# A change to a kernel

A Trainium2 kernel in raw Bass. Each change is traced through the code before it is run; then its result is given, and at the end why.

## The reference

~~~python
import numpy as np
import jax
import jax.numpy as jnp
def _softmax(x, axis=-1):
    return jax.nn.softmax(x, axis=axis)
def _gelu(x):
    return jax.nn.gelu(x, approximate=True)
def _silu(x):
    return jax.nn.silu(x)
def _sigmoid(x):
    return jax.nn.sigmoid(x)
def _layernorm(x, axis=-1, eps=1e-05):
    m = jnp.mean(x, axis=axis, keepdims=True)
    v = jnp.var(x, axis=axis, keepdims=True)
    return (x - m) / jnp.sqrt(v + eps)
def _scatter_add(tgt, idx, src, axis=0):
    return tgt.at[idx].add(src)
def _segment_sum(src, seg, n):
    return jax.ops.segment_sum(src, seg, n)
kernel_name = 'mk_adj_preln_d1_adj_r2_28c775'
def setup_inputs(seed: int=0):
    np.random.seed(seed)
    _w = jnp.asarray
    def _rec_inputs():
        import jax
        import jax.numpy as jnp
        _gk = jax.random.key(seed)
        x = -0.000929 + 1 * jax.random.normal(jax.random.fold_in(_gk, 1), (8192, 128), jnp.float32)
        _a = jax.random.bernoulli(jax.random.fold_in(_gk, 2), 0.000976562, (8192, 8192))
        _af = _a.astype(jnp.float32)
        adj = _af
        return (x, adj)
    x, adj = _rec_inputs()
    def _L0_gnn_setup():
        import jax, jax.numpy as jnp
        import numpy as np
        N, D = (4096, 128)
        EDGE_PROB = 0.005
        COS_EPS = 1e-08
        key = jax.random.key(seed)
        kx, ka = jax.random.split(key)
        x = jax.random.normal(kx, (N, D), dtype=jnp.float32)
        adj = (jax.random.uniform(ka, (N, N)) < EDGE_PROB).astype(jnp.float32)
        return {'t': jnp.float32(0.0), 'x': x, 'adj': adj, 'alpha': jnp.float32(0.5), 'beta': jnp.float32(1.0)}
    _L0_gnn_all = _L0_gnn_setup()
    _L0_gnn_in = {k: v for k, v in _L0_gnn_all.items() if k in ('t', 'alpha', 'beta')}
    del _L0_gnn_all
    return {'x': x, 'adj': adj, 'L0_gnn_t': _L0_gnn_in['t'], 'L0_gnn_alpha': _L0_gnn_in['alpha'], 'L0_gnn_beta': _L0_gnn_in['beta']}
def reference(x, adj, L0_gnn_t, L0_gnn_alpha, L0_gnn_beta):
    import jax
    import jax.numpy as jnp
    def _L0_gnn_ref(t, x, adj, alpha, beta):
        import jax, jax.numpy as jnp
        import numpy as np
        N, D = (4096, 128)
        EDGE_PROB = 0.005
        COS_EPS = 1e-08
        deg = jnp.clip(adj.sum(axis=1), 1.0)
        dis = deg ** (-0.5)
        adj_norm = dis[:, None] * adj * dis[None, :]
        diffusion = adj_norm @ x - x
        norms = jnp.maximum(jnp.linalg.norm(x, axis=-1), COS_EPS)
        sim = x @ x.T / (norms[:, None] * norms[None, :])
        attn = jax.nn.softmax(beta * sim * adj, axis=1)
        attn = jax.lax.stop_gradient(attn)
        return diffusion + jax.nn.sigmoid(alpha) * (attn @ x - x)
    h = jnp.maximum(_layernorm(x, axis=-1), 0.0)
    x = x + _L0_gnn_ref(L0_gnn_t, h, adj, L0_gnn_alpha, L0_gnn_beta)
    return x
_drawn_inputs = setup_inputs
def setup_inputs(seed=0):
    import zlib
    import numpy as np
    out = dict(_drawn_inputs(seed))
    spreads = {}
    factors = {}
    for name, (base, spread) in spreads.items():
        noise = np.random.default_rng([zlib.crc32(name.encode()), seed]).standard_normal(out[name].shape)
        drawn = base * np.exp(spread * noise) if base else spread * noise
        out[name] = jnp.asarray(drawn.astype(out[name].dtype))
    for name, factor in factors.items():
        out[name] = (out[name] * factor).astype(out[name].dtype)
    return out
~~~

## The kernel

This version passes the check below. Parts that the changes do not touch are left out, as marked.

~~~python
import numpy as np
import concourse.bass as bass
from concourse import mybir
P = 128
LN_EPS = 1e-5
COS_EPS = 1e-8
LN_SCALE = 14 * 0.6931471805599453
def gnn_block_kernel(nc, x, adj, alpha, beta, out):
    fp32 = mybir.dt.float32
    fp16 = mybir.dt.float16
    bf16 = mybir.dt.bfloat16
    fp8 = mybir.dt.float8e4
# ... lines 13 to 15 left out
    AX = mybir.AxisListType
    N = x.shape[0]
    TILES = N // P
    CH, Q, W, C, B = 4, 4, 4, 32, 4
    PT = 8
    PW = PT * P
    HALF = 512
    PANELS = TILES // PT
    UNITS = PANELS * TILES
    CHUNKS = PANELS * CH
    BLOCKS = CHUNKS * W
    GW = 16 * P
    HS = P + 2
    XS, ES = 2, 4
# ... lines 30 to 42 stand in the diff
    ADDED = (3, 4, 5)
    RUN_OF = {k: r for r, (p, k0, k1) in enumerate(RUNS) for k in range(k0, k1)}
    SUM_UNITS = [n for n in range(8, UNITS) if n % B in (0, 3) and n != 72 or n % B == 2 and 142 <= n < 182][:8 * CHUNKS]
    DONE = [[((0, 1), False), ((2, 3), True), ((4, 5), False), ((6, 7), True)],
            [((0, 1), False), ((2, 3), True), ((4, 5), True), ((6,), False), ((7,), True)]]
    STORES = [[(0, 4), (4, 8)], [(0, 4), (4, 6), (6, 8)]]
    def slot_of(n):
        return (n + sum(1 for m in AHEAD if m <= n)) % 2
    x_v = x.rearrange("(ch q w c b) d -> ch q c w (b d)", ch=CH, q=Q, w=W, c=C, b=B)
    x_again_v = x.rearrange("(p t r) d -> p r t d", t=PT, r=P)
    out_v = out.rearrange("(p t r) d -> p r t d", t=PT, r=P)
    adj_v = adj.rearrange("(p a c) j -> p c a j", a=32, c=C)
# ... lines 55 to 60 left out
    with ctx:
# ... lines 62 to 65 left out
        def sem(name):
            return ctx.enter_context(nc.semaphore(name))
        arena = sb("arena", [P, 4 * 4096], fp32)
        uT_hi = sb("uT_hi", [P, N], fp16)
# ... lines 70 to 77 left out
        ones32 = sb("ones32", [1, P], fp32)
        same_c = sb("same_c", [P, P], fp32)
        ab_row = sb("ab_row", [1, 2], fp32)
        ab = sb("ab", [P, 2], fp32)
        ebias = sb("ebias", [P, 2], fp32)
        gate = sb("gate", [P, 1], fp32)
        gate_tmp = sb("gate_tmp", [P, 2], fp32)
        neg_1_gate = sb("neg_1_gate", [P, 1], fp32)
# ... lines 86 to 88 left out
        gz = sb("gz", [P, TILES], fp32)
        mv = sb("mv", [P, TILES, 2], fp32)
        va = sb("va", [P, TILES], fp32)
        vb = sb("vb", [P, TILES], fp32)
        vc = sb("vc", [P, TILES], fp32)
        bits_bias = sb("bits_bias", [P, 1], fp32)
        rstd = sb("rstd", [P, TILES], fp32)
        shift = sb("shift", [P, TILES], fp32)
        ssq = sb("ssq", [P, TILES], fp32)
        rnorm = sb("rnorm", [P, TILES], fp32)
        cos_ps = ps("cos_ps", [P, 2, PW], fp32)
        top_ps = ps("top_ps", [P, 4, HALF], fp32)
        ab_ps = top_ps[:, 3, 0:2]
# ... lines 102 to 105 left out
        late_ps = top_ps[:, 3, 256:512]
# ... lines 107 to 109 left out
        rows8 = [arena[:, 4096 * (3 - s):4096 * (4 - s)].bitcast(fp8).rearrange("p (a l) -> p a l", l=HALF)
# ... lines 111 to 115 left out
        x_st = asb[:, :, :].rearrange("p s d -> p (s d)")[:, P:P + N].rearrange("p (s d) -> p s d", d=P)
# ... lines 117 to 133 left out
        slot8 = [s.bitcast(fp8).rearrange("p (w i b) -> p w i b", w=W, b=B) for s in slots]
        slotw = [s.bitcast(u32) for s in slots]
        SL = len(slots)
        hp = ustage[:, 0:2 * PW].rearrange("p (k t d) -> p k t d", k=2, d=P)
        o2 = ptmp[:, :].rearrange("p (k t d) -> p k t d", k=2, d=P)
        acc2 = [cos_ps[:, :, :].rearrange("p a (t k) -> p (a t) k", k=2 * P),
                top_ps[:, :, :].rearrange("p a (t k) -> p (a t) k", k=2 * P)]
        def tile_sums(panel, t):
            return acc2[0][:, 0, :] if (panel, t) == (PANELS - 1, PT - 1) else acc2[panel % 2][:, t, :]
        consts_ready = sem("consts_ready")
        ab_loaded = sem("ab_loaded")
# ... lines 145 to 152 stand in the diff
        ln_ready = sem("ln_ready")
        relu_done = sem("relu_done")
        hvar_ready = sem("hvar_ready")
        norm_root = sem("norm_root")
        rnorm_ready = sem("rnorm_ready")
# ... lines 158 to 161 left out
        u_ready = sem("u_ready")
        u1_ready = sem("u1_ready")
        uT_done = sem("uT_done")
# ... lines 165 to 168 left out
        rows_loaded = [sem(f"rows_loaded{s}") for s in range(RS)]
# ... lines 170 to 192 left out
        base_loaded = [sem(f"base_loaded{s}") for s in range(2)]
        out_ready = sem("out_ready")
        out_stored = [sem(f"out_stored{s}") for s in range(2)]
# ... lines 196 to 220 stand in the diff
            for m in range(BLOCKS):
# ... lines 222 to 229 stand in the diff
                    h_stored(half)
                    for g in range(2):
                        for q in range(Q):
                            sp.dma_start(h_again[half][C * q:C * (q + 1), 16 * g:16 * (g + 1), :].rearrange("c (w b) d -> c w (b d)", b=B),
                                         h_v[2 * half + g, q]).then_inc(h_back[half], 16)
            sp.wait_ge(rows_summed, 8 * CHUNKS)
            for w in range(W):
                sp.wait_ge(at_stored[w], 16 * CHUNKS)
            for k in range(CHUNKS):
                if k == 1:
                    sp.wait_ge(x_done, UNITS)
                elif k == 2:
                    sp.wait_ge(elo_done, UNITS)
                elif k >= 3 and k < SL:
                    sp.wait_ge(y_scaled, 8 * (k - 2))
                if k >= SL:
                    before = k - SL
                    if before % CH == CH - 1:
                        sp.wait_ge(tiles_done, PT // 2 * (before // CH + 1))
                    else:
                        sp.wait_ge(at_used, (CH - 1) * (before // CH) + before % CH + 1)
                sp.dma_start(slotw[k % SL], at_dram[ORDER.index((k // CH, k % CH))]).then_inc(at_loaded[k % SL], 16)
        @block.gpsimd
        def _(pool):
            nc.gpsimd.memset(ones32[:, :], 1.0)
            nc.gpsimd.memset(bits_bias[:, :], 0.5 * 0.6931471805599453 * (127 - 0.045))
            nc.gpsimd.memset(h1[:, :, P:HS], 1.0)
            nc.gpsimd.memset(ident32[:, :], 0.0).then_inc(consts_ready, 1)
            pool.wait_ge(consts_ready, 1)
            nc.gpsimd.affine_select(out=ident32[:, :], in_=ident32[:, :], compare_op=ALU.not_equal, fill=1.0,
                                    base=0, pattern=[[-1, P]], channel_multiplier=1).then_inc(consts_ready, 1)
            def load_rows(k, part):
                panel, ch = ORDER[k]
# ... lines 263 to 305 stand in the diff
            def var_root(g):
# ... lines 307 to 337 stand in the diff
                if run in (0, 2, 6):
                    groups = {0: 1, 2: 2, 6: CH}[run]
                    for g in range(groups):
                        act.wait_ge(h_kept[g], 16 * Q)
                    act.wait_ge(hlo_ready, 4 * groups)
                    act.wait_ge(u_ready, 2 * groups - 1)
                t0 = panel * PT
                for k, n in ((0, 3), (1, 3), (2, 2)):
# ... lines 346 to 352 stand in the diff
                    copy_acc(run)
                act.wait_ge(x_done, n + 1)
                if n >= ES:
                    act.wait_ge(attn_done, n - ES + 1)
                nc.scalar.activation(ehi[:, n % ES, :], xm[:, n % XS, :], ACT.Exp, bias=ebias[:, 0:1],
                                     scale=ab[:, 1:2]).then_inc(ehi_done, 1)
                if n >= XS:
# ... lines 360 to 375 stand in the diff
            def load_base(panel):
                act.dma_start(hp[:, panel % 2, :, :], h_again_v[panel]).then_inc(base_loaded[panel % 2], 16)
                act.dma_start(o2[:, panel % 2, :, :], x_again_v[panel]).then_inc(base_loaded[panel % 2], 16)
            act.wait_ge(dis_ready, 1)
            for g in range(FOURS):
                if g % 8 == 0:
                    act.wait_ge(h_back[g // 8], 16 * 2 * Q)
                if g >= 4:
                    act.wait_ge(y_ready, g - 3)
                for t in range(4):
                    s = g * 4 + t
                    last = nc.scalar.activation(y32[:, g % 4, t * P:(t + 1) * P], h_again[s // 32][:, s % 32, :], ACT.Copy,
                                                scale=dis2[:, s:s + 1])
                last.then_inc(y_scaled, 1)
# ... lines 390 to 393 left out
            for panel in range(PANELS):
                for part, (t0, t1) in enumerate(STORES[panel == PANELS - 1]):
                    act.wait_ge(out_ready, 2 * panel + part + 1)
# ... lines 397 to 403 left out
        def _(dve):
            chain = [0]
            def link(ins):
                chain[0] += 1
                ins.then_inc(vec_chain, 1)
                dve.wait_ge(vec_chain, chain[0])
            def refine_root(value, root, tmp, to):
                for step in range(3):
                    link(nc.vector.scalar_tensor_tensor(out=tmp, in0=value, scalar=-0.5, in1=root, op0=ALU.mult, op1=ALU.mult))
                    link(nc.vector.tensor_tensor(tmp, tmp, root, ALU.mult))
                    last = nc.vector.scalar_tensor_tensor(out=root if step < 2 else to, in0=tmp, scalar=1.5, in1=root,
                                                          op0=ALU.add, op1=ALU.mult)
                    if step < 2:
                        link(last)
                return last
            dve.wait_ge(consts_ready, 2)
            link(nc.vector.tensor_reduce(out=same_c[:, 0:C], in_=ident32[:, :].rearrange("p (q c) -> p c q", q=Q), axis=AX.X, op=ALU.add))
# ... lines 421 to 455 stand in the diff
            def square_sums(g):
                of = slice(16 * g, 16 * (g + 1))
                halves = hstats.rearrange("p s (k m) -> p s k m", m=3)
                link(nc.vector.tensor_copy(hmeans, halves[:, :, :, 1]))
                link(nc.vector.tensor_tensor(hmeans, halves[:, :, :, 1], hmeans, ALU.mult))
# ... lines 461 to 472 stand in the diff
                    link(nc.vector.tensor_copy(near, root))
                link(nc.vector.scalar_tensor_tensor(out=tmp, in0=value, scalar=-0.5, in1=near, op0=ALU.mult, op1=ALU.mult))
                link(nc.vector.tensor_tensor(tmp, tmp, near, ALU.mult))
                last = nc.vector.scalar_tensor_tensor(out=near if step < 2 else to, in0=tmp, scalar=1.5, in1=near,
                                                      op0=ALU.add, op1=ALU.mult)
                if done is None:
                    link(last)
                else:
                    last.then_inc(done, 1)
                    dve.wait_ge(done, 1)
            def late_var(g):
                of = slice(16 * g, 16 * (g + 1))
                link(mean_var(g))
                link(nc.vector.tensor_copy(late_ps[:, 0:16], mv[:, of, 1]))
                nc.vector.tensor_scalar(va[:, of], late_ps[:, 0:16], LN_EPS, None, ALU.add).then_inc(var_ready, 1)
                dve.wait_ge(var_ready, g + 1)
            def late_scale(g, step):
                of = slice(16 * g, 16 * (g + 1))
                if step == 0:
                    dve.wait_ge(std_ready, g + 1)
                late_step(va[:, of], vb[:, of], vc[:, of], rstd[:, of], step)
            def late_shift(g):
                of = slice(16 * g, 16 * (g + 1))
# ... lines 496 to 502 stand in the diff
                    dve.wait_ge(norm_root, g + 1)
                late_step(ssq[:, of], vb[:, of], vc[:, of], rnorm[:, of], step)
            def first_unit_rows():
                dve.wait_ge(rnorm_ready, 1)
                nc.vector.tensor_tensor(unit[0], x_st[:, 0:8, :], rnorm[:, 0:8].unsqueeze(2).to_broadcast([P, 8, P]),
                                        ALU.mult).then_inc(u_ready, 1)
            def late_unit_rows(hb):
                of = slice(8 * hb, 8 * (hb + 1))
                if hb > READY:
                    dve.wait_ge(uT_done, hb)
                link(nc.vector.tensor_copy(late_ps[:, 16:24], rnorm[:, of]))
                nc.vector.tensor_tensor(unit[hb], x_st[:, of, :], late_ps[:, 16:24].unsqueeze(2).to_broadcast([P, 8, P]),
                                        ALU.mult).then_inc(u_ready, 1)
                dve.wait_ge(u_ready, hb)
# ... lines 517 to 540 stand in the diff
                    dve.wait_ge(at_stored[w], 16 * k)
                nc.vector.transpose(at_words[:, w, :].rearrange("p (a r) -> p a r", r=32),
                                    rows_words[k % RS][:, :, 32 * w:32 * (w + 1)]).then_inc(at_ready, 1)
            def sum_rows(k, part):
                if part == 0:
                    dve.wait_ge(rows_loaded[k % RS], 16 * Q * (k // RS + 1))
                of = slice(64 * (k % 4) + 8 * part, 64 * (k % 4) + 8 * (part + 1))
                nc.vector.tensor_reduce(out=pairs_ps[:, of], in_=rows_pairs[k % RS][:, 8 * part:8 * (part + 1), :],
                                        axis=AX.X, op=ALU.add).then_inc(rows_summed, 1)
            def sum_bytes(batch):
# ... lines 551 to 563 left out
                for col, part in parts:
                    last = nc.vector.tensor_reduce(out=rowsums[:, col:col + 32], in_=part, axis=AX.XY, op=ALU.add)
                last.then_inc(rowsums_ready, 1)
# ... lines 567 to 570 left out
            def add_acc(run):
# ... lines 572 to 575 left out
                for k, n in ((0, 3), (1, 3), (2, 2)):
                    of = slice(t0 + 3 * k, t0 + 3 * k + n)
                    last = nc.vector.tensor_tensor(asb[:, of, 0:P + 1], top_ps[:, k, 0:n * HS].rearrange("p (t d) -> p t d", d=HS)[:, :, 0:P + 1],
                                                   asb[:, of, 0:P + 1], ALU.add)
                last.then_inc(acc_added, 1)
            def clip_deg():
                dve.wait_ge(deg_done, 1)
                for k in range(4):
                    on = slice(C * k, C * (k + 1))
                    nc.vector.tensor_scalar(degs[on, TILES:2 * TILES], deg_ps[on, :, k],
                                            1.0 / EIGHT, 1.0, ALU.mult, ALU.max).then_inc(deg_ready, 1)
# ... lines 587 to 591 left out
            def late_dis(step):
                if step == 0:
                    dve.wait_ge(deg_root, 1)
                    dve.wait_ge(deg_in_place, Q)
                late_step(degs[:, :], dis2[:, :], small[:, :], dis2[:, :], step, dis_ready if step == 2 else None)
            def masked(n):
                m = n // B
                dve.wait_ge(at_ready, m + 1)
                dve.wait_ge(cos_done, n + 1)
                if n >= XS:
# ... lines 602 to 614 stand in the diff
                masked(n)
                for run in ADDED:
                    if n == 16 * RUNS[run][2] + LAG - 1:
                        add_acc(run)
                if n % B == 1 and n // B + 1 < BLOCKS:
                    turn(n // B + 1)
                elif n in SUM_UNITS:
                    piece = SUM_UNITS.index(n)
                    sum_rows(piece // 8, piece % 8)
                if n in XSTATS:
# ... lines 625 to 645 stand in the diff
                    sum_bytes(n // TILES - 1)
                elif n % TILES == TILES - 10 and n > 2 * TILES:
                    sum_bytes(n // TILES)
# ... lines 649 to 664 left out
            for panel in range(PANELS):
# ... lines 666 to 669 left out
                for t in range(PT):
                    u = panel * PT + t
                    last = nc.vector.scalar_tensor_tensor(out=o[:, t, :], in0=asb[:, u, 0:P], scalar=gz[:, u:u + 1],
                                                          in1=o[:, t, :], op0=ALU.mult, op1=ALU.add)
                link(last)
                for tiles, store in DONE[panel == PANELS - 1]:
                    done += 1
                    dve.wait_ge(tiles_done, done)
                    for part in range(2):
                        for t in tiles:
                            last = nc.vector.scalar_tensor_tensor(out=o[:, t, :], in0=tile_sums(panel, t)[:, part * P:(part + 1) * P],
# ... lines 681 to 685 left out
                    if store:
                        last.then_inc(out_ready, 1)
        @block.tensor
        def _(pe):
            pe.wait_ge(ab_loaded, 32)
            pe.wait_ge(consts_ready, 1)
            nc.tensor.matmul(ab_ps, ones32[0:1, :], ab_row[0:1, :], start=True, stop=True).then_inc(ab_bcast, 1)
            pe.wait_ge(consts_ready, 2)
            def transposed(hb, slot):
                if hb == 1:
                    pe.wait_ge(u1_ready, 1)
# ... lines 697 to 707 left out
            def cosines(n):
# ... lines 709 to 718 left out
                for m, (mine, src) in enumerate(((uT_hi, uT_hi), (uT_hi, uT_lo), (uT_lo, uT_hi))):
                    for q in range(2):
                        last = nc.tensor.matmul(cos_ps[:, slot_of(n), q * HALF:(q + 1) * HALF].rearrange("p (w z) -> p w z", w=W),
                                                own(mine, s), columns(src, panel, q),
                                                start=(m == 0), stop=(m == 2), skip_group_check=True)
                last.then_inc(cos_done, 1)
# ... lines 725 to 731 left out
            def degrees_to_tiles():
                pe.wait_ge(place_ready, Q)
                pe.wait_ge(deg_ready, 4)
                for b in range(B):
                    last = nc.tensor.matmul(top_ps[:, 3, 256 + TILES * b:256 + TILES * (b + 1)],
                                            place[:, b].rearrange("k q c -> k (q c)"), degs[:, TILES:2 * TILES],
                                            start=(b == 0), stop=True, skip_group_check=True)
                last.then_inc(deg_moved, 1)
            def sums(n):
# ... lines 741 to 743 left out
                first, final = n == 16 * k0, n == 16 * k1 - 1
# ... lines 745 to 757 left out
                for t in range(PT):
# ... lines 759 to 761 left out
                    nc.tensor.matmul(top_ps[:, bank, col:col + P + 1], head, h1[:, s, 0:P + 1],
                                     start=(first and t % 3 == 0), stop=final, skip_group_check=True)
                    nc.tensor.matmul(top_ps[:, bank, col:col + P], head, hlo[:, s, :],
                                     start=False, stop=final, skip_group_check=True)
# ... lines 766 to 777 stand in the diff
                    if n in AHEAD:
                        pe.wait_ge(x_done, n - 1)
                        transposed(AHEAD[n], (slot_of(n) + 1) % 2)
# ... lines 781 to 783 left out
            for k in range(CHUNKS):
# ... lines 785 to 797 left out
                if ch < CH - 1:
                    for j in range(16):
                        if panel == 0 and j % 4 == 0:
                            pe.wait_ge(y_ready, 4 * ch + j // 4 + 1)
                        for t in range(PT):
                            last = one(j, t)
                    last.then_inc(at_used, 1)
                else:
                    if panel == 0:
                        pe.wait_ge(y_ready, FOURS)
                    for tiles, _ in DONE[panel == PANELS - 1]:
                        for j in range(16):
                            for t in tiles:
                                last = one(j, t)
                        last.then_inc(tiles_done, 1)
# ... lines 813 to 828 left out
~~~

## The check

Each version is built for the chip and then run in the instruction-level simulator with its race detector on. The run must end, and the outputs must be finite and agree with the reference within bounds. A version can fail by a data race, a semaphore race, a deadlock, NaN or inf, wrong values, a read of memory that it has not written, or a refusal by the build. The simulator fills memory that was never written with NaN and refuses most reads of bytes that still belong to an earlier tile.

## Change 1, to the kernel above

~~~diff
--- before.py
+++ after.py
@@ -30,13 +30,14 @@
     HB = TILES // 8
     READY = 2
     WARM = 24
+    KEPT_WARM = 9
     LAG = 3
     RS = 3
     EIGHT = 56
     PAIR = 256 * EIGHT
     FOURS = TILES // 4
     MAGIC = 1.5 * 2.0 ** 23
-    AHEAD = {23: 2, 31: 3, 67: 4, 79: 5, 99: 6, 107: 7}
+    AHEAD = {27: 2, 31: 3, 87: 4, 91: 5, 107: 6, 111: 7}
     ORDER = [(0, 0), (1, 0), (1, 1), (2, 1), (2, 0), (0, 1), (0, 2), (0, 3), (1, 2), (1, 3), (2, 2), (2, 3)]
     ORDER += [(p, ch) for p in range(3, PANELS) for ch in range(CH)]
     RUNS = [(0, 0, 1), (1, 1, 3), (2, 3, 5), (0, 5, 8), (1, 8, 10), (2, 10, 12)] + [(p, CH * p, CH * (p + 1)) for p in range(3, PANELS)]
@@ -145,8 +146,15 @@
         ab_bcast = sem("ab_bcast")
         ab_copied = sem("ab_copied")
         alpha_exp = sem("alpha_exp")
-        scalars_ready = sem("scalars_ready")
         x_loaded = [sem(f"x_loaded{g}") for g in range(CH)]
+        rows_first = sem("rows_first")
+        means_ready = sem("means_ready")
+        centred = sem("centred")
+        root_chain = sem("root_chain")
+        rstd_ready = sem("rstd_ready")
+        first_scaled = sem("first_scaled")
+        second_scaled = sem("second_scaled")
+        uT_head = sem("uT_head")
         vec_chain = sem("vec_chain")
         var_ready = sem("var_ready")
         std_ready = sem("std_ready")
@@ -196,25 +204,30 @@
         block = ctx.enter_context(nc.Block())
         @block.sync
         def _(sp):
-            sp.dma_start(ab_row[0:1, 0:1], alpha).then_inc(ab_loaded, 16)
-            sp.dma_start(ab_row[0:1, 1:2], beta).then_inc(ab_loaded, 16)
             def load_x(g, q):
                 sp.dma_start(x_st[C * q:C * (q + 1), 16 * g:16 * (g + 1), :].rearrange("c (w b) d -> c w (b d)", b=B),
                              x_v[g, q]).then_inc(x_loaded[g], 16)
             def keep_h(g):
-                sp.wait_ge(relu_done, 16 * (g + 1))
+                if g == 0:
+                    sp.wait_ge(first_scaled, 1)
+                    sp.wait_ge(second_scaled, 8)
+                else:
+                    sp.wait_ge(relu_done, 16 * g)
                 for q in range(Q):
                     sp.dma_start(h_v[g, q], x_st[C * q:C * (q + 1), 16 * g:16 * (g + 1), :].rearrange("c (w b) d -> c w (b d)", b=B)
                                  ).then_inc(h_kept[g], 16)
-            for g in range(2):
-                load_x(g, 0)
-                load_x(g, 1)
+            load_x(0, 0)
+            load_x(0, 1)
+            sp.dma_start(ab_row[0:1, 0:1], alpha).then_inc(ab_loaded, 16)
+            sp.dma_start(ab_row[0:1, 1:2], beta).then_inc(ab_loaded, 16)
+            sp.wait_ge(x_loaded[0], 16 * Q)
+            for q in range(Q):
+                load_x(1, q)
             sp.wait_ge(rows_loaded[0], 16 * Q)
             for g in range(2, CH):
                 for q in range(Q):
                     load_x(g, q)
             keep_h(0)
-            keep_h(1)
             def h_stored(half):
                 sp.wait_ge(h_kept[2 * half], 16 * Q)
                 sp.wait_ge(h_kept[2 * half + 1], 16 * Q)
@@ -222,8 +235,8 @@
                 w = m % W
                 sp.wait_ge(at_ready, m + 1)
                 sp.dma_start(at_dram[m // W, :, 1024 * w:1024 * (w + 1)], at_words[:, w, :]).then_inc(at_stored[w], 16)
-                if m in (14, 21):
-                    keep_h(2 if m == 14 else 3)
+                if m in (6, 19, 25):
+                    keep_h({6: 1, 19: 2, 25: 3}[m])
                 if m // W in (CHUNKS - 3, CHUNKS - 2) and w == W - 1:
                     half = m // W - (CHUNKS - 3)
                     sp.wait_ge(rows_summed, 8 * (m // W + 1))
@@ -263,43 +276,70 @@
                 q = part
                 pool.dma_start(rows8[k % RS][C * q:C * (q + 1), :, :],
                                adj_v[panel][:, :, 2048 * ch + 512 * q:2048 * ch + 512 * (q + 1)]).then_inc(rows_loaded[k % RS], 16)
+            def load_first_rows(half, q, signal):
+                pool.dma_start(rows8[0][C * q:C * (q + 1), :, 256 * half:256 * (half + 1)],
+                               adj_v[0][:, :, 512 * q + 256 * half:512 * q + 256 * (half + 1)]).then_inc(signal, 16)
             pool.wait_ge(x_loaded[0], 16 * Q)
-            for k in range(RS):
-                for part in range(Q):
-                    load_rows(k, part)
+            for q in range(Q):
+                load_first_rows(0, q, rows_first)
+            for q in range(Q):
+                load_first_rows(1, q, rows_loaded[0])
+            steps = [0]
+            def link(ins):
+                steps[0] += 1
+                ins.then_inc(root_chain, 1)
+                pool.wait_ge(root_chain, steps[0])
+            def first_rstd():
+                of = slice(0, 16)
+                pool.wait_ge(std_ready, 1)
+                for step in range(3):
+                    link(nc.gpsimd.tensor_tensor(vc[:, of], va[:, of], vb[:, of], ALU.mult))
+                    link(nc.gpsimd.tensor_tensor(vc[:, of], vc[:, of], vb[:, of], ALU.mult))
+                    link(nc.gpsimd.tensor_scalar(vc[:, of], vc[:, of], -0.5, 1.5, ALU.mult, ALU.add))
+                    if step < 2:
+                        link(nc.gpsimd.tensor_tensor(vb[:, of], vb[:, of], vc[:, of], ALU.mult))
+                    else:
+                        nc.gpsimd.tensor_tensor(rstd[:, of], vb[:, of], vc[:, of], ALU.mult).then_inc(rstd_ready, 1)
+            def scale_first_half():
+                pool.wait_ge(rstd_ready, 1)
+                pool.wait_ge(u_ready, 1)
+                nc.gpsimd.tensor_tensor(x_st[:, 0:8, :], x_st[:, 0:8, :], rstd[:, 0:8].unsqueeze(2).to_broadcast([P, 8, P]),
+                                        ALU.mult).then_inc(first_scaled, 1)
+            first_rstd()
+            for q in range(Q):
+                load_rows(1, q)
+            scale_first_half()
             def tail_of_h(four):
                 tiles = slice(4 * four, 4 * (four + 1))
                 pool.wait_ge(hhi_ready, four // 2 + 1)
                 nc.gpsimd.tensor_tensor(hlo[:, tiles, :], x_st[:, tiles, :], h1[:, tiles, 0:P], ALU.subtract).then_inc(hlo_ready, 1)
-            for four in range(4):
-                tail_of_h(four)
+            tail_of_h(0)
+            tail_of_h(1)
             def rest(n):
                 pool.wait_ge(ef_done, n + 1)
                 if n >= ES:
                     pool.wait_ge(attn_done, n - ES + 1)
                 nc.gpsimd.tensor_tensor(elo[:, n % ES, :], ef[:, n % XS, :], ehi[:, n % ES, :], ALU.subtract).then_inc(elo_done, 1)
             def first_unit(k):
-                return max(16 * (k - RS) + 13, SUM_UNITS[8 * (k - RS) + 7] + 1)
-            tails = {7: 4, 9: 5, 11: 6, 13: 7, 44: 8, 47: 9, 59: 10, 62: 11, 70: 12, 73: 13, 80: 14, 83: 15}
+                return 1 if k < RS else max(16 * (k - RS) + 13, SUM_UNITS[8 * (k - RS) + 7] + 1)
+            tails = {2: 2, 4: 3, 13: 4, 15: 5, 20: 6, 23: 7, 60: 8, 63: 9, 74: 10, 77: 11, 88: 12, 91: 13, 98: 14, 101: 15}
             for n in range(UNITS):
                 rest(n)
                 if n in tails:
                     tail_of_h(tails[n])
-                for k in range(RS, CHUNKS):
+                for k in range(RS - 1, CHUNKS):
                     part, odd = divmod(n - first_unit(k), 2)
                     if 0 <= part < Q and not odd:
-                        if part == 0:
+                        if part == 0 and k >= RS:
                             pool.wait_ge(rows_summed, 8 * (k - RS + 1))
                             pool.wait_ge(at_ready, W * (k - RS + 1))
                         load_rows(k, part)
         @block.scalar
         def _(act):
-            for g in range(2):
-                for q in range(2, Q):
-                    act.dma_start(x_st[C * q:C * (q + 1), 16 * g:16 * (g + 1), :].rearrange("c (w b) d -> c w (b d)", b=B),
-                                  x_v[g, q]).then_inc(x_loaded[g], 16)
-            act.wait_ge(ab_copied, 1)
-            nc.scalar.activation(gate_tmp[:, 0:1], ab[:, 0:1], ACT.Exp, scale=-1.0).then_inc(alpha_exp, 1)
+            for q in range(2, Q):
+                act.dma_start(x_st[C * q:C * (q + 1), 0:16, :].rearrange("c (w b) d -> c w (b d)", b=B), x_v[0, q]).then_inc(x_loaded[0], 16)
+            act.wait_ge(consts_ready, 1)
+            nc.scalar.activation(gz[0:1, 0:1], ones32[0:1, 0:1], ACT.Exp)
             def rough_root(root, value):
                 half = 0.5 * 0.6931471805599453
                 return nc.scalar.activation(root, value.bitcast(mybir.dt.int32), ACT.Exp, scale=-half / 2 ** 23, bias=bits_bias[:, 0:1])
@@ -307,31 +347,50 @@
                 of = slice(16 * g, 16 * (g + 1))
                 act.wait_ge(var_ready, g + 1)
                 rough_root(vb[:, of], va[:, of]).then_inc(std_ready, 1)
+            def centred_first_half():
+                act.wait_ge(means_ready, 1)
+                for s in range(8):
+                    nc.scalar.activation(x_st[:, s, :], x_st[:, s, :], ACT.Relu, bias=shift[:, s:s + 1]).then_inc(centred, 1)
+            def scale_second_half():
+                act.wait_ge(rstd_ready, 1)
+                act.wait_ge(u1_ready, 1)
+                for s in range(8, 16):
+                    nc.scalar.activation(x_st[:, s, :], x_st[:, s, :], ACT.Copy, scale=rstd[:, s:s + 1]).then_inc(second_scaled, 1)
             def relu(g, first, last):
-                act.wait_ge(ln_ready, g + 1)
+                act.wait_ge(ln_ready, g)
                 for s in range(16 * g + first, 16 * g + last):
                     nc.scalar.activation(x_st[:, s, :], x_st[:, s, :], ACT.Relu, scale=rstd[:, s:s + 1],
                                          bias=shift[:, s:s + 1]).then_inc(relu_done, 1)
             def ssq_root(g):
                 of = slice(16 * g, 16 * (g + 1))
                 act.wait_ge(hvar_ready, g + 1)
-                rough_root(vb[:, of], ssq[:, of]).then_inc(norm_root, 1)
+                rough_root(vb[:, of] if g else vb[:, 16:32], ssq[:, of]).then_inc(norm_root, 1)
             def head_of_h(hb):
-                act.wait_ge(relu_done, 8 * (hb + 1))
+                if hb == 0:
+                    act.wait_ge(first_scaled, 1)
+                elif hb == 1:
+                    act.wait_ge(second_scaled, 8)
+                else:
+                    act.wait_ge(relu_done, 8 * (hb - 1))
                 nc.scalar.activation(h1[:, 8 * hb:8 * (hb + 1), 0:P], x_st[:, 8 * hb:8 * (hb + 1), :], ACT.Copy).then_inc(hhi_ready, 1)
             def second_unit_rows():
                 act.wait_ge(rnorm_ready, 1)
                 for s in range(8, 16):
                     last = nc.scalar.activation(unit[1][:, s - 8, :], x_st[:, s, :], ACT.Copy, scale=rnorm[:, s:s + 1])
                 last.then_inc(u1_ready, 1)
+            def copy_head(hb):
+                act.wait_ge(uT_done, hb + 1)
+                nc.scalar.activation(uT_hi[:, PW * hb:PW * (hb + 1)], cos_ps[:, hb, :], ACT.Copy).then_inc(uT_head, 1)
+            centred_first_half()
             var_root(0)
-            relu(0, 0, 16)
-            var_root(1)
             ssq_root(0)
             second_unit_rows()
+            copy_head(0)
+            copy_head(1)
             head_of_h(0)
-            head_of_h(1)
-            relu(1, 0, 16)
+            act.wait_ge(ab_copied, 1)
+            nc.scalar.activation(gate_tmp[:, 0:1], ab[:, 0:1], ACT.Exp, scale=-1.0).then_inc(alpha_exp, 1)
+            scale_second_half()
             def copy_acc(run):
                 panel, _, behind = RUNS[run]
                 act.wait_ge(attn_done, 16 * behind)
@@ -346,7 +405,8 @@
                     last = nc.scalar.activation(asb[:, t0 + 3 * k:t0 + 3 * k + n, 0:P + 1],
                                                 top_ps[:, k, 0:n * HS].rearrange("p (t d) -> p t d", d=HS)[:, :, 0:P + 1], ACT.Copy)
                 last.then_inc(acc_copied, 1)
-            act.wait_ge(scalars_ready, 1)
+            RELU1 = {4: (0, 1), 5: (1, 3), 6: (3, 4), 7: (4, 5), 8: (5, 6), 9: (6, 8), 10: (8, 9), 11: (9, 10), 12: (10, 11), 13: (11, 13),
+                     14: (13, 14), 15: (14, 15), 16: (15, 16)}
             for n in range(UNITS):
                 run = RUN_OF[(n - LAG) // 16] if n >= LAG else 0
                 if n >= 16 and n - LAG + 1 == 16 * RUNS[run][2] and run not in ADDED:
@@ -360,16 +420,18 @@
                     act.wait_ge(elo_done, n - XS + 1)
                 nc.scalar.activation(ef[:, n % XS, :], xm[:, n % XS, :], ACT.Exp, bias=ebias[:, 0:1],
                                      scale=ab[:, 1:2]).then_inc(ef_done, 1)
-                if n in (3, 5, 38, 56, 64, 76):
-                    head_of_h({3: 2, 5: 3, 38: 4, 56: 5, 64: 6, 76: 7}[n])
-                elif n in (7, 55, 87):
-                    ssq_root({7: 1, 55: 2, 87: 3}[n])
-                elif n in (17, 39):
-                    var_root({17: 2, 39: 3}[n])
-                if 25 <= n < 49 and n % 3 != 0:
-                    relu(2, (n - 25) // 3 * 2 + (n - 25) % 3, (n - 25) // 3 * 2 + (n - 25) % 3 + 1)
-                elif 52 <= n < 76 and n % 3 != 0:
-                    relu(3, (n - 52) // 3 * 2 + (n - 52) % 3, (n - 52) // 3 * 2 + (n - 52) % 3 + 1)
+                if n in (1, 11, 17, 57, 71, 85, 95):
+                    head_of_h({1: 1, 11: 2, 17: 3, 57: 4, 71: 5, 85: 6, 95: 7}[n])
+                elif n in (18, 79, 99):
+                    ssq_root({18: 1, 79: 2, 99: 3}[n])
+                if n in (1, 38, 54):
+                    var_root({1: 1, 38: 2, 54: 3}[n])
+                if n in RELU1:
+                    relu(1, *RELU1[n])
+                elif 45 <= n < 69 and n % 3 != 2:
+                    relu(2, (n - 45) // 3 * 2 + (n - 45) % 3, (n - 45) // 3 * 2 + (n - 45) % 3 + 1)
+                elif 70 <= n < 94 and n % 3 != 0:
+                    relu(3, (n - 70) // 3 * 2 + (n - 70) % 3, (n - 70) // 3 * 2 + (n - 70) % 3 + 1)
                 if n == UNITS - 4:
                     act.wait_ge(deg_in_place, Q)
                     rough_root(dis2[:, :], degs[:, :]).then_inc(deg_root, 1)
@@ -421,35 +483,44 @@
             nc.vector.tensor_copy(same_c[:, C:2 * C], same_c[:, 0:C])
             link(nc.vector.tensor_copy(same_c[:, 2 * C:3 * C], same_c[:, 0:C]))
             nc.vector.tensor_copy(same_c[:, 3 * C:4 * C], same_c[:, 0:C]).then_inc(same_ready, 1)
-            dve.wait_ge(ab_bcast, 1)
-            link(nc.vector.tensor_copy(ab[:, :], ab_ps))
-            link(nc.vector.tensor_scalar(ebias[:, 1:2], ab[:, 1:2], 0.0, -1.0, ALU.max, ALU.mult))
-            nc.vector.tensor_scalar(ebias[:, 0:1], ebias[:, 1:2], LN_SCALE, None, ALU.add).then_inc(ab_copied, 1)
-            dve.wait_ge(alpha_exp, 1)
-            link(nc.vector.tensor_scalar(gate_tmp[:, 1:2], gate_tmp[:, 0:1], 1.0, None, ALU.add))
-            link(nc.vector.reciprocal(gate[:, :], gate_tmp[:, 1:2]))
-            nc.vector.tensor_scalar(neg_1_gate[:, :], gate[:, :], -1.0, -1.0, ALU.mult, ALU.add).then_inc(scalars_ready, 1)
+            def exp_scalars():
+                dve.wait_ge(ab_bcast, 1)
+                link(nc.vector.tensor_copy(ab[:, :], ab_ps))
+                link(nc.vector.tensor_scalar(ebias[:, 1:2], ab[:, 1:2], 0.0, -1.0, ALU.max, ALU.mult))
+                nc.vector.tensor_scalar(ebias[:, 0:1], ebias[:, 1:2], LN_SCALE, None, ALU.add).then_inc(ab_copied, 1)
+            def gate_scalars():
+                dve.wait_ge(alpha_exp, 1)
+                link(nc.vector.tensor_scalar(gate_tmp[:, 1:2], gate_tmp[:, 0:1], 1.0, None, ALU.add))
+                link(nc.vector.reciprocal(gate[:, :], gate_tmp[:, 1:2]))
+                link(nc.vector.tensor_scalar(neg_1_gate[:, :], gate[:, :], -1.0, -1.0, ALU.mult, ALU.add))
             def stats_of_x(g, first, last):
                 dve.wait_ge(x_loaded[g], 16 * Q)
                 for s in range(first, last):
                     ins = nc.vector.bn_stats(out=stats[:, s, :], in_=x_st[:, 16 * g + s, :])
                 link(ins)
-            def mean_var(g):
-                for s in range(16):
+            def mean_var(g, first=0, last=16):
+                for s in range(first, last):
                     ins = nc.vector.bn_aggr(out=mv[:, 16 * g + s, :], in_=stats[:, s, :])
                 return ins
-            def early_var(g):
-                of = slice(16 * g, 16 * (g + 1))
-                link(mean_var(g))
-                nc.vector.tensor_scalar(va[:, of], mv[:, of, 1], LN_EPS, None, ALU.add).then_inc(var_ready, 1)
-            def early_shift(g):
-                of = slice(16 * g, 16 * (g + 1))
-                dve.wait_ge(std_ready, g + 1)
-                link(refine_root(va[:, of], vb[:, of], vc[:, of], rstd[:, of]))
-                nc.vector.scalar_tensor_tensor(out=shift[:, of], in0=mv[:, of, 0], scalar=-1.0, in1=rstd[:, of],
-                                               op0=ALU.mult, op1=ALU.mult).then_inc(ln_ready, 1)
+            def first_means(half):
+                of = slice(8 * half, 8 * (half + 1))
+                link(mean_var(0, 8 * half, 8 * (half + 1)))
+                minus = nc.vector.tensor_scalar(shift[:, of], mv[:, of, 0], -1.0, None, ALU.mult)
+                if half == 0:
+                    minus.then_inc(means_ready, 1)
+                else:
+                    link(minus)
+            def first_var():
+                nc.vector.tensor_scalar(va[:, 0:16], mv[:, 0:16, 1], LN_EPS, None, ALU.add).then_inc(var_ready, 1)
+            def centred_second_half():
+                for s in range(8, 16):
+                    last = nc.vector.tensor_scalar(x_st[:, s, :], x_st[:, s, :], shift[:, s:s + 1], 0.0, ALU.add, ALU.max)
+                link(last)
             def stats_of_h(g, first, last):
-                dve.wait_ge(relu_done, 16 * g + last)
+                if g:
+                    dve.wait_ge(relu_done, 16 * (g - 1) + last)
+                elif first == 0:
+                    dve.wait_ge(centred, last)
                 for s in range(first, last):
                     ins = nc.vector.bn_stats(out=hstats[:, s, :], in_=x_st[:, 16 * g + s, :])
                 link(ins)
@@ -461,12 +532,18 @@
                 link(nc.vector.scalar_tensor_tensor(out=hmeans, in0=hmeans, scalar=P / 2.0, in1=halves[:, :, :, 2],
                                                     op0=ALU.mult, op1=ALU.add))
                 link(nc.vector.tensor_reduce(out=late_ps[:, 0:16], in_=hmeans, axis=AX.X, op=ALU.add))
-                nc.vector.tensor_scalar(ssq[:, of], late_ps[:, 0:16], COS_EPS * COS_EPS, None, ALU.max).then_inc(hvar_ready, 1)
+                if g:
+                    last = nc.vector.tensor_scalar(ssq[:, of], late_ps[:, 0:16], COS_EPS * COS_EPS, None, ALU.max)
+                else:
+                    dve.wait_ge(var_ready, 1)
+                    last = nc.vector.scalar_tensor_tensor(out=ssq[:, of], in0=va[:, of], scalar=COS_EPS * COS_EPS, in1=late_ps[:, 0:16],
+                                                          op0=ALU.mult, op1=ALU.max)
+                last.then_inc(hvar_ready, 1)
                 dve.wait_ge(hvar_ready, g + 1)
-            def early_norms(g):
-                of = slice(16 * g, 16 * (g + 1))
-                dve.wait_ge(norm_root, g + 1)
-                refine_root(ssq[:, of], vb[:, of], vc[:, of], rnorm[:, of]).then_inc(rnorm_ready, 1)
+            def first_norms():
+                of, apart = slice(0, 16), slice(16, 32)
+                dve.wait_ge(norm_root, 1)
+                refine_root(ssq[:, of], vb[:, apart], vc[:, apart], rnorm[:, of]).then_inc(rnorm_ready, 1)
             def late_step(value, root, tmp, to, step, done=None):
                 near = late_ps[:, 0:value.shape[-1]]
                 if step == 0:
@@ -496,7 +573,7 @@
                 link(nc.vector.tensor_copy(late_ps[:, 0:16], rstd[:, of]))
                 nc.vector.scalar_tensor_tensor(out=shift[:, of], in0=mv[:, of, 0], scalar=-1.0, in1=late_ps[:, 0:16],
                                                op0=ALU.mult, op1=ALU.mult).then_inc(ln_ready, 1)
-                dve.wait_ge(ln_ready, g + 1)
+                dve.wait_ge(ln_ready, g)
             def late_norms(g, step):
                 of = slice(16 * g, 16 * (g + 1))
                 if step == 0:
@@ -517,24 +594,32 @@
             def copy_uT(hb, slot):
                 dve.wait_ge(uT_done, hb + 1)
                 of = slice(PW * hb, PW * (hb + 1))
-                link(nc.vector.tensor_copy(uT_hi[:, of], cos_ps[:, slot, :]))
+                if hb < READY:
+                    dve.wait_ge(uT_head, hb + 1)
+                else:
+                    link(nc.vector.tensor_copy(uT_hi[:, of], cos_ps[:, slot, :]))
                 nc.vector.tensor_tensor(uT_lo[:, of], cos_ps[:, slot, :], uT_hi[:, of], ALU.subtract).then_inc(uT_copied, 1)
-            stats_of_x(0, 0, 16)
-            early_var(0)
-            early_shift(0)
-            stats_of_x(1, 0, 16)
-            early_var(1)
-            for four in range(4):
-                stats_of_h(0, 4 * four, 4 * (four + 1))
+            for half in range(2):
+                stats_of_x(0, 8 * half, 8 * (half + 1))
+                first_means(half)
+            first_var()
+            centred_second_half()
+            dve.wait_ge(ab_bcast, 1)
+            for half in range(2):
+                stats_of_h(0, 8 * half, 8 * (half + 1))
             square_sums(0)
-            early_norms(0)
+            first_norms()
             first_unit_rows()
-            early_shift(1)
+            exp_scalars()
+            stats_of_x(1, 0, 8)
             copy_uT(0, 0)
+            stats_of_x(1, 8, 11)
             copy_uT(1, 1)
             def turn(m):
                 k, w = m // W, m % W
-                if w == 0:
+                if m == 0:
+                    dve.wait_ge(rows_first, 16 * Q)
+                elif m == 2 or k and w == 0:
                     dve.wait_ge(rows_loaded[k % RS], 16 * Q * (k // RS + 1))
                 if m >= W:
                     dve.wait_ge(x_done, B * (m - W + 1))
@@ -602,13 +687,15 @@
                     dve.wait_ge(ef_done, n - XS + 1)
                 nc.vector.tensor_tensor(xm[:, n % XS, :], cos_ps[:, slot_of(n), :], at8[:, m % W, :, n % B], ALU.mult).then_inc(x_done, 1)
             turn(0)
-            XSTATS = {6: (2, 0, 4), 7: (2, 4, 9), 8: (2, 9, 10), 9: (2, 10, 11), 11: (2, 11, 12), 12: (2, 12, 13), 13: (2, 13, 14),
-                      14: (2, 14, 16), 24: (3, 0, 1), 25: (3, 1, 2), 27: (3, 2, 3), 28: (3, 3, 4), 29: (3, 4, 5), 30: (3, 5, 6),
-                      32: (3, 6, 7), 33: (3, 7, 8), 34: (3, 8, 13), 35: (3, 13, 14), 36: (3, 14, 15), 37: (3, 15, 16)}
-            HSTATS = {0: (1, 0, 4), 2: (1, 4, 8), 3: (1, 8, 12), 4: (1, 12, 16),
-                      46: (2, 0, 5), 47: (2, 5, 6), 48: (2, 6, 7), 49: (2, 7, 8), 50: (2, 8, 13), 51: (2, 13, 14), 52: (2, 14, 15), 53: (2, 15, 16),
-                      75: (3, 0, 1), 76: (3, 1, 2), 77: (3, 2, 3), 80: (3, 3, 4), 81: (3, 4, 5), 82: (3, 5, 10),
-                      83: (3, 10, 11), 84: (3, 11, 12), 85: (3, 12, 14), 86: (3, 14, 16)}
+            XSTATS = {0: (1, 11, 16),
+                      20: (2, 0, 1), 21: (2, 1, 2), 24: (2, 2, 3), 25: (2, 3, 4), 28: (2, 4, 5), 29: (2, 5, 6), 32: (2, 6, 7), 33: (2, 7, 8),
+                      34: (2, 8, 13), 35: (2, 13, 14), 36: (2, 14, 15), 37: (2, 15, 16),
+                      46: (3, 0, 5), 47: (3, 5, 6), 48: (3, 6, 7), 49: (3, 7, 8), 50: (3, 8, 13), 51: (3, 13, 14), 52: (3, 14, 15), 53: (3, 15, 16)}
+            HSTATS = {8: (1, 0, 1), 9: (1, 1, 2), 10: (1, 2, 6), 11: (1, 6, 7), 12: (1, 7, 8), 13: (1, 8, 9), 14: (1, 9, 11), 15: (1, 11, 12),
+                      16: (1, 12, 13), 17: (1, 13, 14), 18: (1, 14, 16),
+                      62: (2, 0, 5), 66: (2, 5, 10), 67: (2, 10, 11), 68: (2, 11, 12), 69: (2, 12, 13), 71: (2, 13, 14), 72: (2, 14, 15),
+                      73: (2, 15, 16), 84: (3, 0, 1), 85: (3, 1, 2), 88: (3, 2, 3), 89: (3, 3, 4), 92: (3, 4, 5), 93: (3, 5, 6), 94: (3, 6, 11),
+                      95: (3, 11, 12), 96: (3, 12, 13), 97: (3, 13, 14), 98: (3, 14, 16)}
             for n in range(UNITS):
                 if n in AHEAD:
                     copy_uT(AHEAD[n], (slot_of(n) + 1) % 2)
@@ -625,21 +712,26 @@
                     stats_of_x(*XSTATS[n])
                 if n in HSTATS:
                     stats_of_h(*HSTATS[n])
-                if n in (15, 38):
-                    late_var(2 if n == 15 else 3)
-                elif n in (19, 20, 21, 41, 42, 43):
-                    late_scale(2 if n < 30 else 3, (n - 19) % 22)
-                elif n in (22, 45):
-                    late_shift(2 if n == 22 else 3)
-                elif n in (6, 54, 86):
-                    square_sums({6: 1, 54: 2, 86: 3}[n])
-                elif n in (10, 58, 90):
+                if n in (2, 38, 54):
+                    late_var({2: 1, 38: 2, 54: 3}[n])
+                elif n in (3, 42, 58):
                     for step in range(2):
-                        late_norms({10: 1, 58: 2, 90: 3}[n], step)
-                elif n in (14, 61, 93):
-                    late_norms({14: 1, 61: 2, 93: 3}[n], 2)
-                elif n in (18, 26, 62, 70, 94, 102):
-                    late_unit_rows({18: 2, 26: 3, 62: 4, 70: 5, 94: 6, 102: 7}[n])
+                        late_scale({3: 1, 42: 2, 58: 3}[n], step)
+                elif n in (4, 43, 59):
+                    late_scale({4: 1, 43: 2, 59: 3}[n], 2)
+                elif n in (5, 44, 60):
+                    late_shift({5: 1, 44: 2, 60: 3}[n])
+                elif n in (18, 78, 98):
+                    square_sums({18: 1, 78: 2, 98: 3}[n])
+                elif n in (22, 82, 102):
+                    for step in range(2):
+                        late_norms({22: 1, 82: 2, 102: 3}[n], step)
+                elif n in (23, 83, 103):
+                    late_norms({23: 1, 83: 2, 103: 3}[n], 2)
+                elif n in (26, 30, 86, 90, 106, 110):
+                    late_unit_rows({26: 2, 30: 3, 86: 4, 90: 5, 106: 6, 110: 7}[n])
+                elif n == 6:
+                    gate_scalars()
                 elif n == 186:
                     make_place()
                 if n in (74, 138):
@@ -766,12 +858,12 @@
                     last = nc.tensor.matmul(top_ps[:, bank, col:col + P + 1], tail, h1[:, s, 0:P + 1],
                                             start=False, stop=final, skip_group_check=True)
                 last.then_inc(attn_done, 1)
-            pe.wait_ge(relu_done, 16)
+            pe.wait_ge(centred, 8)
             for k in range(WARM):
                 nc.tensor.matmul(cos_ps[:, 0, 0:P], ident32[:, :], ident32[:, :], start=True, stop=True)
             transposed(0, 0)
             transposed(1, 1)
-            for k in range(WARM):
+            for k in range(KEPT_WARM):
                 nc.tensor.matmul(top_ps[:, 0, 0:P], ident32[:, :], ident32[:, :], start=True, stop=True)
             for n in range(UNITS + LAG):
                 if n < UNITS:
~~~

### Trace

1. Hunks in order.
   - Constants: `KEPT_WARM = 9`, new `AHEAD`.
   - Semaphores: `scalars_ready` goes; eight are added.
   - SP: x group 0 first, then alpha and beta, group 1 after `x_loaded[0]`; `keep_h` moves to m = 6, 19, 25.
   - Pool: `rows8[0]` loads in two halves; `first_rstd` runs on `va`/`vb`/`vc`/`rstd` 0:16; `x_st[:, 0:8]` is scaled; new `tails`; k = 2 loads inside the loop.
   - ACT: early Exp into `gz[0:1, 0:1]`, centring, scaling of rows 8..15, `copy_head`, `RELU1`, moved roots and heads.
   - DVE: split means, `first_norms` on `vb`/`vc` 16:32, moved statistics, norms and unit rows, new turn waits.
   - PE: waits `centred` 8; fewer warm matmuls.

2. Is the mathematics unchanged for group 0? Rows become relu(x − mean), without rstd. Cosine rows divide by their own norm, so a positive scale cancels. The floor becomes `in0=va[:, of], scalar=COS_EPS * COS_EPS, in1=late_ps[:, 0:16]` with mult then max, which is eps²·va, the matching floor. Pool's Newton step is v·y·y, then −0.5 and +1.5, times y: a correct inverse root from the rough Exp root. Rows are multiplied by rstd before `head_of_h`, `tail_of_h` and `keep_h(0)`.

3. Operands. Pool touches only SBUF (`va`, `vb`, `vc`, `rstd`, `x_st`), so the ban on GpSimd access to PSUM is kept. The new `scalar_tensor_tensor` has one PSUM input, `late_ps`, within VectorE's limit of one. `link` on Pool waits after each step, which covers the Trainium skill's warning that consecutive Pool instructions are no barrier between cores.

4. In-place order on `x_st` 0..15. DVE links `bn_stats` of 0..7 before the negated means raise `means_ready`; ACT then centres 0..7 while DVE reads 8..15. `stats_of_h(0,0,8)` waits `centred` 8. Rows 8..15 are centred by DVE itself and linked. Pool scales 0..7 after `u_ready` 1, which `first_unit_rows` raises after reading them. ACT scales 8..15 after `u1_ready`, its own last read; DVE's statistics precede `rnorm_ready`, which ACT awaited. `keep_h(0)` waits `first_scaled` 1 and `second_scaled` 8, both full totals.

5. Scratch overlap. Pool uses `vb`/`vc` 0:16 while `first_norms` uses 16:32: disjoint. `var_root(1)` rewrites `vb` 16:32 only after `var_ready` 2, raised on DVE at n=2, behind `first_norms`. `late_ps` shares bank 3 with the PE write of `ab_ps`. Could those collide? `dve.wait_ge(ab_bcast, 1)` stands before `square_sums(0)`, so the matmul has completed.

6. Start-up cycle? DVE first waits `ab_bcast`, which needs only DMAs and constants. `exp_scalars` follows `first_unit_rows`. ACT runs `copy_head(0)` and `copy_head(1)`, where PE needs `u1_ready` from `second_unit_rows` just before. `head_of_h(0)` needs Pool's `first_scaled`, which needs `rstd_ready` and `u_ready`; both come without ACT going further. `copy_uT` awaits `uT_head` before reading `cos_ps`, so ACT and DVE never read one slot together and `uT_copied` also covers `uT_hi`.

7. Row halves. `rows_words` column 32w is byte 128w, so w = 0, 1 lie in bytes 0..255, the first half. `turn(0)` waits `rows_first` 64; `turn(2)` waits `rows_loaded[0]` 64, which four second-half DMAs supply. The sources 512q + 256·half match the old slice with ch = 0. k = 2 loads at n = 1, 3, 5, 7 into an unused slot and is turned at n = 29. k = 3 starts at n = 24 (`SUM_UNITS[7]` is 23), after its two waits.

8. Loop waits, first trips. ACT n=1 waits `var_ready` 2; DVE reaches it at n=2 needing only `ef_done` 1. DVE n=3 waits `std_ready` 2 from ACT n=1. ACT n=4 `relu(1,0,1)` waits `ln_ready` 1 from DVE n=5, whose `masked(5)` needs `ef_done` 4, already given. `ln_ready` now counts from group 1, and both waits were lowered to `g`. `gate_scalars` at n=6 waits `alpha_exp`, raised before the loop; ACT's removed `scalars_ready` wait is replaced by `ab_copied` for `ab` and `ebias`.

9. Middle trips. `RELU1` totals after ACT n = 8, 9, 10, 12, 13, 16 are 6, 8, 9, 11, 13, 16; `HSTATS` asks 6 at 10, 8 at 12, 9 at 13, 11 at 14, 12 at 15, 16 at 18. Group 2 covers rows 0..15 over n = 45..67, group 3 over 70..92; statistics at 73 and 98 follow. Heads at 57, 71, 85, 95 ask 24, 32, 40, 48, all reached. No other write to `late_ps[:, 0:16]` falls between steps 42/43, 58/59, 22/23, 82/83 or 102/103.

10. Does `keep_h` on SP stall stores into a cycle? At m=6 SP waits `relu_done` 16 (ACT n=16); the first withheld store, m=7, is needed by `turn(11)` at n=41. At m=19 it waits 32, met by n=67; m=25 waits 48, met by n=92. No cycle.

11. `AHEAD`. Chunk (1,1) starts at n=32 and needs blocks 2, 3: done at 27, 31. (0,2) starts at 96: 87, 91. (0,3) starts at 112: 107, 111. At 27 `slot_of` is 0, the transpose takes slot 1, and `x_done` 26 has freed unit 25. Unit rows are written at 26, 30, 86, 90, 106, 110, one unit ahead.

12. `asb` aliases `x_st`. Run 0's copy at n=18 covers x rows 0..7 and waits `h_kept[0]`, `hlo_ready` 4 and `u_ready` 1; tails 2 and 3 run at n = 2, 4. Run 2 at n=82 waits `u_ready` 3, reached at n=30.

13. Does PE need all four early tails before `sums(0)`? Its waits in lines 745 to 757 are left out. A per-four wait passes; a wait for 4 at the first unit would stall against `attn_done` at ACT n=4. The printed lines do not decide it.

14. The riskiest new access is Pool's in-place scaling of `x_st[:, 0:8]`, closed by `pool.wait_ge(u_ready, 1)`. The residue is the unseen `hlo_ready` wait. No fault follows from the printed lines; a pass is expected.

Verdict before the run: it passes the check (chance of passing: 77 in 100).

### Result

The version passed the check.

## Why change 1 passed

A near version failed with a data race:

~~~text
PsumBankConflict: PSUM bank conflict (core 0): DVE WRITE(top_ps) and the earlier PE WRITE(top_ps) both use PSUM bank 7, partitions 0-31, and nothing orders them: the earlier instruction is PE instruction #1 and engine DVE is only synchronized with PE instructions through #0.
Prior Instruction I-8973 :  PE Matmult wait:S[consts_ready]>=1 out=[dt.float32@top_ps_set+1536:[[2048, 128], [1, 2]]] in=[dt.float32@ab_row_set:[[2, 1], [1, 2]], dt.float32@ones32_set:[[128, 1], [1, 128]]] start_tensor_calc=True stop_tensor_calc=True tile_size=(32, 128) tile_position=(0, 0)  update:S[ab_bcast]++1
[cut]
~~~

From that version to this one:

~~~diff
--- before.py
+++ after.py
@@ -605,4 +605,5 @@
             first_var()
             centred_second_half()
+            dve.wait_ge(ab_bcast, 1)
             for half in range(2):
                 stats_of_h(0, 8 * half, 8 * (half + 1))
~~~

The change moves the scalar setup into `exp_scalars()`, called after `first_unit_rows()`. Its `dve.wait_ge(ab_bcast, 1)` used to stand before all of DVE's statistics work. Meanwhile PE still writes `ab_ps`, which is `top_ps[:, 3, 0:2]`, and DVE's group 0 norms write `late_ps`, which is `top_ps[:, 3, 256:512]`. The columns differ but the bank is the same.

The near version lacks only the wait before `stats_of_h`. Its message names a DVE write of `top_ps` and PE instruction #1, the matmul that updates `ab_bcast`, both in PSUM bank 7, with DVE ordered only through PE #0. The DVE instruction is cut from the message. It is likely one in `stats_of_h` or `square_sums`; the storage of `hstats` and `hmeans` is not printed, while `out=late_ps[:, 0:16]` is certainly in that bank.

The restored `dve.wait_ge(ab_bcast, 1)` precedes all of these. PE raises the semaphore on the matmul itself, so its completion is what DVE awaits. The matmul needs only `ab_loaded` 32 and `consts_ready` 1, so no cycle arises.

The deciding rule comes from the message and the Trainium skill's PSUM page: two engines must be ordered by bank and quadrant, not by address. A chip run of either version is not run.

The trace in hindsight. Step 5 decided it: it asked whether `late_ps` could collide with the write of `ab_ps` and closed it with the added wait. Step 14 ranked another access as riskiest.

Step 6 is false in "DVE first waits `ab_bcast`": DVE earlier waits `consts_ready` 2 and `x_loaded[0]` 64. Its conclusion stands, since neither wait depends on ACT's later work.

The pass settles step 13 in the simulator: the left-out `hlo_ready` waits did not stall. Step 7's "unused slot", step 9's claim of no other `late_ps` write and step 12's "x rows 0..7" rest partly on left-out aliases, `sum_bytes` lines and the shape of `asb`.

To carry over. When a block holding a cross-engine wait is moved later, list every earlier access to the PSUM bank that the wait ordered, including writes to disjoint columns, and find the line that now orders each.
